# Second-choice expert outputs scaled on the Scalar engine for three of the four units, with the mixing timetable moved to suit

A Trainium2 kernel in raw Bass, reviewed for correctness before it was run.

## The reference

~~~python
import numpy as np
import jax
import jax.numpy as jnp
def _softmax(x, axis=-1):
    return jax.nn.softmax(x, axis=axis)
def _gelu(x):
    return jax.nn.gelu(x, approximate=True)
def _silu(x):
    return jax.nn.silu(x)
def _sigmoid(x):
    return jax.nn.sigmoid(x)
def _layernorm(x, axis=-1, eps=1e-05):
    m = jnp.mean(x, axis=axis, keepdims=True)
    v = jnp.var(x, axis=axis, keepdims=True)
    return (x - m) / jnp.sqrt(v + eps)
def _scatter_add(tgt, idx, src, axis=0):
    return tgt.at[idx].add(src)
def _segment_sum(src, seg, n):
    return jax.ops.segment_sum(src, seg, n)
kernel_name = 'mk_metaformer_d2_conv_nchw512_r4_cc1b7e'
def setup_inputs(seed: int=0):
    np.random.seed(seed)
    _w = jnp.asarray
    def _rec_inputs():
        import jax
        import jax.numpy as jnp
        _gk = jax.random.key(seed)
        x = -7.109e-05 + 0.9999 * jax.random.normal(jax.random.fold_in(_gk, 1), (2, 128, 64, 64), jnp.float32)
        return x
    x = _rec_inputs()
    def _L0_conv_setup():
        import jax, jax.numpy as jnp
        import numpy as np
        B, C, H, W = (2, 128, 64, 64)
        EPS = 1e-05
        def _dwconv(x, k):
            return jax.lax.conv_general_dilated(x, k, window_strides=(1, 1), padding='VALID', dimension_numbers=('NCHW', 'OIHW', 'NCHW'), feature_group_count=x.shape[1])
        def _bn_relu(y, gamma, beta):
            m = jnp.mean(y, axis=(0, 2, 3), keepdims=True)
            v = jnp.var(y, axis=(0, 2, 3), keepdims=True)
            yn = (y - m) * jax.lax.rsqrt(v + EPS)
            return jax.nn.relu(yn * gamma.reshape(1, -1, 1, 1) + beta.reshape(1, -1, 1, 1))
        key = jax.random.key(seed)
        ks = jax.random.split(key, 11)
        inp = {'x': jax.random.normal(ks[0], (B, C, H, W), dtype=jnp.float32), 'w1': jax.random.normal(ks[1], (C, 1, H, 1), dtype=jnp.float32) * 0.05, 'w2': jax.random.normal(ks[2], (C, 1, 1, W), dtype=jnp.float32) * 0.05, 'g1': jax.random.uniform(ks[3], (C,), dtype=jnp.float32) + 0.5, 'b1': jax.random.normal(ks[4], (C,), dtype=jnp.float32) * 0.1, 'g2': jax.random.uniform(ks[5], (C,), dtype=jnp.float32) + 0.5, 'b2': jax.random.normal(ks[6], (C,), dtype=jnp.float32) * 0.1, 'lw1': jax.random.normal(ks[7], (2 * C, C), dtype=jnp.float32) * 0.02, 'lb1': jax.random.normal(ks[8], (2 * C,), dtype=jnp.float32) * 0.02, 'lw2': jax.random.normal(ks[9], (C, 2 * C), dtype=jnp.float32) * 0.02, 'lb2': jax.random.normal(ks[10], (C,), dtype=jnp.float32) * 0.02}
        return inp
    _L0_conv_all = _L0_conv_setup()
    _L0_conv_in = {k: v for k, v in _L0_conv_all.items() if k in ('w1', 'w2', 'g1', 'b1', 'g2', 'b2', 'lw1', 'lb1', 'lw2', 'lb2')}
    del _L0_conv_all
    def _L0_ffn_setup():
        import jax, jax.numpy as jnp
        import numpy as np
        TOP_K = 2
        def _moe_forward(x, Wr, br, W1, b1, W2, b2):
            leading = x.shape[:-1]
            d = x.shape[-1]
            E = Wr.shape[0]
            xf = x.reshape(-1, d)
            N = xf.shape[0]
            logits = xf @ Wr.T + br
            routing = jax.nn.softmax(logits, axis=-1)
            sel_w, sel_idx = jax.lax.top_k(routing, TOP_K)
            sel_w = sel_w / jnp.sum(sel_w, axis=-1, keepdims=True)
            combine = jnp.zeros((N, E), dtype=xf.dtype).at[jnp.arange(N)[:, None], sel_idx].add(sel_w)
            h = jax.nn.gelu(jnp.einsum('nd,edf->enf', xf, W1) + b1[:, None, :])
            y = jnp.einsum('enf,efd->end', h, W2) + b2[:, None, :]
            out = jnp.einsum('ne,end->nd', combine, y)
            return out.reshape(*leading, d)
        key = jax.random.key(seed)
        ks = jax.random.split(key, 7)
        d_model, d_ff, E = (128, 512, 8)
        B, S = (2, 512)
        std = 0.02
        return {'x': jax.random.normal(ks[0], (B, S, d_model), dtype=jnp.float32), 'Wr': jax.random.normal(ks[1], (E, d_model), dtype=jnp.float32) * std, 'br': jnp.zeros((E,), dtype=jnp.float32), 'W1': jax.random.normal(ks[2], (E, d_model, d_ff), dtype=jnp.float32) * (1.0 / np.sqrt(d_model)), 'b1': jnp.zeros((E, d_ff), dtype=jnp.float32), 'W2': jax.random.normal(ks[3], (E, d_ff, d_model), dtype=jnp.float32) * (1.0 / np.sqrt(d_ff)), 'b2': jnp.zeros((E, d_model), dtype=jnp.float32)}
    _L0_ffn_all = _L0_ffn_setup()
    _L0_ffn_in = {k: v for k, v in _L0_ffn_all.items() if k in ('Wr', 'br', 'W1', 'b1', 'W2', 'b2')}
    del _L0_ffn_all
    def _L1_conv_setup():
        import jax, jax.numpy as jnp
        import numpy as np
        KERNELS = (1, 3, 5, 7, 9, 11, 13)
        def _maxpool_same(x, k):
            if k == 1:
                return x
            return jax.lax.reduce_window(x, -jnp.inf, jax.lax.max, window_dimensions=(1, 1, k, k), window_strides=(1, 1, 1, 1), padding='SAME')
        key = jax.random.key(seed)
        k_x, k_w1, k_b1, k_w2, k_b2 = jax.random.split(key, 5)
        b, c, h, w = (8, 128, 16, 16)
        c16 = c // 16
        x = jax.random.normal(k_x, (b, c, h, w), dtype=jnp.float32)
        w1 = jax.random.normal(k_w1, (c16, c), dtype=jnp.float32) * (1.0 / np.sqrt(c))
        b1 = jax.random.normal(k_b1, (c16,), dtype=jnp.float32) * 0.1
        w2 = jax.random.normal(k_w2, (c, c16), dtype=jnp.float32) * (1.0 / np.sqrt(c16))
        b2 = jax.random.uniform(k_b2, (c,), dtype=jnp.float32, minval=0.0, maxval=6.0)
        return {'x': x, 'w1': w1, 'b1': b1, 'w2': w2, 'b2': b2}
    _L1_conv_all = _L1_conv_setup()
    _L1_conv_in = {k: v for k, v in _L1_conv_all.items() if k in ('w1', 'b1', 'w2', 'b2')}
    del _L1_conv_all
    def _L1_ffn_setup():
        import jax, jax.numpy as jnp
        import numpy as np
        TOP_K = 2
        key = jax.random.key(seed)
        ks = jax.random.split(key, 4)
        B, S, D, H, E = (2, 1024, 128, 512, 8)
        scale_in = 1.0 / np.sqrt(D)
        scale_h = 1.0 / np.sqrt(H)
        return {'x': jax.random.normal(ks[0], (B, S, D), dtype=jnp.float32), 'gate_w': jax.random.normal(ks[1], (D, E), dtype=jnp.float32) * scale_in, 'gate_b': jnp.zeros((E,), dtype=jnp.float32), 'w1': jax.random.normal(ks[2], (E, D, H), dtype=jnp.float32) * scale_in, 'b1': jnp.zeros((E, H), dtype=jnp.float32), 'w2': jax.random.normal(ks[3], (E, H, D), dtype=jnp.float32) * scale_h, 'b2': jnp.zeros((E, D), dtype=jnp.float32)}
    _L1_ffn_all = _L1_ffn_setup()
    _L1_ffn_in = {k: v for k, v in _L1_ffn_all.items() if k in ('gate_w', 'gate_b', 'w1', 'b1', 'w2', 'b2')}
    del _L1_ffn_all
    return {'x': x, 'L0_conv_w1': _L0_conv_in['w1'], 'L0_conv_w2': _L0_conv_in['w2'], 'L0_conv_g1': _L0_conv_in['g1'], 'L0_conv_b1': _L0_conv_in['b1'], 'L0_conv_g2': _L0_conv_in['g2'], 'L0_conv_b2': _L0_conv_in['b2'], 'L0_conv_lw1': _L0_conv_in['lw1'], 'L0_conv_lb1': _L0_conv_in['lb1'], 'L0_conv_lw2': _L0_conv_in['lw2'], 'L0_conv_lb2': _L0_conv_in['lb2'], 'L0_ffn_Wr': _L0_ffn_in['Wr'], 'L0_ffn_br': _L0_ffn_in['br'], 'L0_ffn_W1': _L0_ffn_in['W1'], 'L0_ffn_b1': _L0_ffn_in['b1'], 'L0_ffn_W2': _L0_ffn_in['W2'], 'L0_ffn_b2': _L0_ffn_in['b2'], 'L1_conv_w1': _L1_conv_in['w1'], 'L1_conv_b1': _L1_conv_in['b1'], 'L1_conv_w2': _L1_conv_in['w2'], 'L1_conv_b2': _L1_conv_in['b2'], 'L1_ffn_gate_w': _L1_ffn_in['gate_w'], 'L1_ffn_gate_b': _L1_ffn_in['gate_b'], 'L1_ffn_w1': _L1_ffn_in['w1'], 'L1_ffn_b1': _L1_ffn_in['b1'], 'L1_ffn_w2': _L1_ffn_in['w2'], 'L1_ffn_b2': _L1_ffn_in['b2']}
def reference(x, L0_conv_w1, L0_conv_w2, L0_conv_g1, L0_conv_b1, L0_conv_g2, L0_conv_b2, L0_conv_lw1, L0_conv_lb1, L0_conv_lw2, L0_conv_lb2, L0_ffn_Wr, L0_ffn_br, L0_ffn_W1, L0_ffn_b1, L0_ffn_W2, L0_ffn_b2, L1_conv_w1, L1_conv_b1, L1_conv_w2, L1_conv_b2, L1_ffn_gate_w, L1_ffn_gate_b, L1_ffn_w1, L1_ffn_b1, L1_ffn_w2, L1_ffn_b2):
    import jax
    import jax.numpy as jnp
    def _L0_conv_ref(x, w1, w2, g1, b1, g2, b2, lw1, lb1, lw2, lb2):
        import jax, jax.numpy as jnp
        import numpy as np
        B, C, H, W = (2, 128, 64, 64)
        EPS = 1e-05
        def _dwconv(x, k):
            return jax.lax.conv_general_dilated(x, k, window_strides=(1, 1), padding='VALID', dimension_numbers=('NCHW', 'OIHW', 'NCHW'), feature_group_count=x.shape[1])
        def _bn_relu(y, gamma, beta):
            m = jnp.mean(y, axis=(0, 2, 3), keepdims=True)
            v = jnp.var(y, axis=(0, 2, 3), keepdims=True)
            yn = (y - m) * jax.lax.rsqrt(v + EPS)
            return jax.nn.relu(yn * gamma.reshape(1, -1, 1, 1) + beta.reshape(1, -1, 1, 1))
        b, c, h, w = x.shape
        xl1 = _bn_relu(_dwconv(x, w1), g1, b1)
        xl2 = _bn_relu(_dwconv(x, w2), g2, b2)
        dot_cb = jnp.einsum('bck,bck->cb', xl1[:, :, 0, :], xl2[:, :, :, 0])
        num = dot_cb.reshape(b, c)
        num = num @ lw1.T + lb1
        num = num @ lw2.T + lb2
        num = jax.nn.softmax(num, axis=1)
        return x * num[:, :, None, None]
    def _L0_ffn_ref(x, Wr, br, W1, b1, W2, b2):
        import jax, jax.numpy as jnp
        import numpy as np
        TOP_K = 2
        def _moe_forward(x, Wr, br, W1, b1, W2, b2):
            leading = x.shape[:-1]
            d = x.shape[-1]
            E = Wr.shape[0]
            xf = x.reshape(-1, d)
            N = xf.shape[0]
            logits = xf @ Wr.T + br
            routing = jax.nn.softmax(logits, axis=-1)
            sel_w, sel_idx = jax.lax.top_k(routing, TOP_K)
            sel_w = sel_w / jnp.sum(sel_w, axis=-1, keepdims=True)
            combine = jnp.zeros((N, E), dtype=xf.dtype).at[jnp.arange(N)[:, None], sel_idx].add(sel_w)
            h = jax.nn.gelu(jnp.einsum('nd,edf->enf', xf, W1) + b1[:, None, :])
            y = jnp.einsum('enf,efd->end', h, W2) + b2[:, None, :]
            out = jnp.einsum('ne,end->nd', combine, y)
            return out.reshape(*leading, d)
        return _moe_forward(x, Wr, br, W1, b1, W2, b2)
    def _L1_conv_ref(x, w1, b1, w2, b2):
        import jax, jax.numpy as jnp
        import numpy as np
        KERNELS = (1, 3, 5, 7, 9, 11, 13)
        def _maxpool_same(x, k):
            if k == 1:
                return x
            return jax.lax.reduce_window(x, -jnp.inf, jax.lax.max, window_dimensions=(1, 1, k, k), window_strides=(1, 1, 1, 1), padding='SAME')
        b, c, h, w = x.shape
        n_k = len(KERNELS)
        gap = jnp.mean(x, axis=(2, 3))
        hmid = jax.nn.relu(jnp.einsum('bc,ec->be', gap, w1) + b1)
        score = jnp.einsum('be,ce->bc', hmid, w2) + b2
        s = jax.nn.relu(score)
        q_s = jnp.clip(jnp.floor(jax.lax.stop_gradient(s)), 0, n_k - 2).astype(jnp.int32)
        q_b = q_s + 1
        pools = jnp.stack([_maxpool_same(x, k) for k in KERNELS], axis=2)
        s_out = jnp.take_along_axis(pools, q_s[:, :, None, None, None], axis=2)[:, :, 0]
        b_out = jnp.take_along_axis(pools, q_b[:, :, None, None, None], axis=2)[:, :, 0]
        frac_b = (s - q_s.astype(s.dtype))[:, :, None, None]
        frac_s = (q_b.astype(s.dtype) - s)[:, :, None, None]
        return frac_b * b_out + frac_s * s_out + x
    def _L1_ffn_ref(x, gate_w, gate_b, w1, b1, w2, b2):
        import jax, jax.numpy as jnp
        import numpy as np
        TOP_K = 2
        B, S, D = x.shape
        E = gate_w.shape[1]
        flat_x = x.reshape(-1, D)
        gate_logits = flat_x @ gate_w + gate_b
        raw_weights = jax.nn.softmax(gate_logits, axis=-1)
        top_w, top_idx = jax.lax.top_k(raw_weights, TOP_K)
        one_hot = jax.nn.one_hot(top_idx, E, dtype=flat_x.dtype)
        gate_output = (one_hot * top_w[..., None]).sum(axis=-2)
        h = jax.nn.gelu(jnp.einsum('td,edh->teh', flat_x, w1) + b1, approximate=False)
        expert_out = jnp.einsum('teh,ehd->ted', h, w2) + b2
        combined = jnp.einsum('ted,te->td', expert_out, gate_output)
        return combined.reshape(B, S, -1)
    def _gn(v, G=32, eps=1e-05):
        B_, C_, H_, W_ = v.shape
        g = v.reshape(B_, G, C_ // G, H_, W_)
        m = jnp.mean(g, axis=(2, 3, 4), keepdims=True)
        s = jnp.var(g, axis=(2, 3, 4), keepdims=True)
        return ((g - m) / jnp.sqrt(s + eps)).reshape(v.shape)
    def _ln_c(v, eps=1e-06):
        m = jnp.mean(v, axis=1, keepdims=True)
        s = jnp.var(v, axis=1, keepdims=True)
        return (v - m) / jnp.sqrt(s + eps)
    def _ln_t(v, eps=1e-05):
        m = jnp.mean(v, axis=-1, keepdims=True)
        s = jnp.var(v, axis=-1, keepdims=True)
        return (v - m) / jnp.sqrt(s + eps)
    def _to_tokens(v):
        B_, C_, H_, W_ = v.shape
        return v.reshape(B_, C_, H_ * W_).transpose(0, 2, 1)
    def _from_tokens(t, like):
        B_, C_, H_, W_ = like.shape
        return t.transpose(0, 2, 1).reshape(B_, C_, H_, W_)
    x = x + _L0_conv_ref(_ln_c(x), L0_conv_w1, L0_conv_w2, L0_conv_g1, L0_conv_b1, L0_conv_g2, L0_conv_b2, L0_conv_lw1, L0_conv_lb1, L0_conv_lw2, L0_conv_lb2)
    t = _to_tokens(x)
    t = t + _L0_ffn_ref(_ln_t(t), L0_ffn_Wr, L0_ffn_br, L0_ffn_W1, L0_ffn_b1, L0_ffn_W2, L0_ffn_b2)
    x = _from_tokens(t, x)
    x = x + _L1_conv_ref(_ln_c(x), L1_conv_w1, L1_conv_b1, L1_conv_w2, L1_conv_b2)
    t = _to_tokens(x)
    t = t + _L1_ffn_ref(_ln_t(t), L1_ffn_gate_w, L1_ffn_gate_b, L1_ffn_w1, L1_ffn_b1, L1_ffn_w2, L1_ffn_b2)
    x = _from_tokens(t, x)
    return x
_drawn_inputs = setup_inputs
def setup_inputs(seed=0):
    import zlib
    import numpy as np
    out = dict(_drawn_inputs(seed))
    spreads = {'L0_ffn_br': (0.0, 0.1),
     'L0_ffn_b1': (0.0, 0.1),
     'L0_ffn_b2': (0.0, 0.1),
     'L1_ffn_gate_b': (0.0, 0.494),
     'L1_ffn_b1': (0.0, 0.8),
     'L1_ffn_b2': (0.0, 0.555)}
    factors = {'L0_conv_w1': 9.415,
     'L0_conv_w2': 11.219,
     'L0_conv_g1': 3.623,
     'L0_conv_b1': 5.53,
     'L0_conv_g2': 3.778,
     'L0_conv_b2': 21.026,
     'L0_conv_lb1': 64.0,
     'L0_conv_lb2': 40.974,
     'L1_conv_w1': 2.799}
    for name, (base, spread) in spreads.items():
        noise = np.random.default_rng([zlib.crc32(name.encode()), seed]).standard_normal(out[name].shape)
        drawn = base * np.exp(spread * noise) if base else spread * noise
        out[name] = jnp.asarray(drawn.astype(out[name].dtype))
    for name, factor in factors.items():
        out[name] = (out[name] * factor).astype(out[name].dtype)
    return out
~~~

## The kernel before

This version passed the check below.

Parts that the change does not touch are left out, as marked.

~~~python
from contextlib import ExitStack
import numpy as np
import concourse.bass as bass
from concourse import mybir
ALU = mybir.AluOpType
ACT = mybir.ActivationFunctionType
AX = mybir.AxisListType
F32 = mybir.dt.float32
BF16 = mybir.dt.bfloat16
I32 = mybir.dt.int32
U32 = mybir.dt.uint32
P = 128
IMAGES, SIDE = 2, 64
TOKENS = SIDE * SIDE
BLOCKS = TOKENS // P
GROUP = 4
GROUPS = BLOCKS // GROUP
EXPERTS, CHOICES, HIDDEN = 8, 2, 512
CHUNKS = HIDDEN // P
PAIRS = CHOICES * TOKENS
SLOTS = 256
HALVES = SLOTS // P
FULL = -((EXPERTS * P - PAIRS) // SLOTS)
SPLIT = -((2 * FULL - (PAIRS - EXPERTS) // P - EXPERTS) // HALVES)
TILES = FULL + SPLIT
LOADS = FULL + SPLIT * HALVES
EMPTY = 2 * PAIRS
RING = 4
W_RING = 6
QUARTERS = 4
KERNELS = 7
BANDS = 3
SHARED = SIDE * 3 // 4
UNITS = 4
HALF = BLOCKS // 2
BIAS = 2 * HIDDEN
EXPERT = BIAS + CHUNKS + 1
FIRST = 5 * P + 7
LATER = 3 * EXPERTS + 1
ROWS = 3 * P + 1
W_AHEAD = 4
G_AHEAD = 4
RUNS = [(0, 1), (2, 3)]
AFTER_UP, AFTER_DOWN = 0.3, 0.6
def mixing(b, read, state, norm, route, slots, rows, invert):
    u = 2 + b
    steps = [(read, "outputs", b, 0, 1, 2, 3)]
    steps += [(state[q], "mix_state", b, q) for q in range(QUARTERS)]
    steps += [(norm, "mix_norm", b, *range(QUARTERS)), (norm, "mix_score", b), (norm + AFTER_UP, "mix_score_out", b)]
    for half in range(2):
        steps += [(route[half], "route_turn", u, half), (route[half], "route_products", u, half)]
    steps += [(slots, "route_slots", u), (slots, "route_exp", u)]
    steps += [(rows[q], "route_rows", u, q) for q in range(QUARTERS)]
    steps += [(invert[i], "route_invert", u, *divmod(i, 2)) for i in range(2 * CHOICES)]
    return steps + [(rows[-1], "route_store", u)]
WHEN = [
    [(4, "route_turn", 1, 0), (6, "route_turn", 1, 1), (8, "route_products", 1, 0), (10, "route_products", 1, 1),
     (13, "route_exp", 1), (13.3, "route_slots", 1), (20, "route_invert", 1, 0, 0), (21, "route_invert", 1, 0, 1),
     (23, "route_invert", 1, 1, 0), (24, "route_invert", 1, 1, 1), (26, "route_store", 1)],
    mixing(0, read=3, state=(6, 7, 7.6, 8), norm=11, route=(28.6, 29.3), slots=32, rows=(31, 32.6, 33, 34),
           invert=(35.6, 36.6, 37, 38)),
    mixing(1, read=0, state=(2, 2.6, 3, 4), norm=5, route=(23.6, 24.3), slots=26.6, rows=(26, 27, 27.6, 28),
           invert=(29, 30, 30.6, 31)),
    [(8, "outputs", 2, 0), (10, "outputs", 2, 1), (12, "outputs", 2, 2), (14, "outputs", 2, 3),
     (24, "last_store", 0), (TILES + 2, "outputs", 3, *range(GROUPS)), (TILES + 2, "last_store", 1)],
]
class Count:
    def __init__(self, sem, eng):
        self.sem, self.eng, self.n = sem, eng, 0
    def step(self, ins=None):
        self.n += 1
        if ins is not None:
            ins.then_inc(self.sem, 1)
    def wait(self, back=0):
        self.eng.wait_ge(self.sem, self.n - back)
class Tile:
    def __init__(self, unit, j):
        self.s = unit * TILES + j
        run = next(r for r in RUNS if unit in r)
        self.first, self.last = run[0] * TILES, (run[-1] + 1) * TILES - 1
    def at(self, d=0):
        return divmod(self.s + d, TILES)
    def has(self, d=0):
        return self.first <= self.s + d <= self.last
    def old(self, d):
        return self.s + d >= 0
    def done(self, d=0, per=1, part=None):
        return (self.s + d) * per + (per if part is None else part)
    def slot(self, n, d=0):
        return (self.s + d) % n
    def landed(self, d=0, each=1):
        return ((self.s + d) // RING + 1) * 16 * each
    def parts(self, d=0):
        return HALVES if self.at(d)[1] >= FULL else 1
    def load(self, h=0, d=0):
        unit, at = self.at(d)
        return unit * LOADS + (at if at < FULL else FULL + HALVES * (at - FULL) + h)
def columns(t, d=0):
    n = t.parts(d)
    return [(h, slice(h * SLOTS // n, (h + 1) * SLOTS // n)) for h in range(n)]
def tile_of_load(n):
    unit, i = divmod(n, LOADS)
    return unit * TILES + (i if i < FULL else FULL + (i - FULL) // HALVES)
def tile_steps(unit, step, between):
    extra = 2 * ends_run(unit)
    def insert(at):
        if round(at, 1) in between:
            between[round(at, 1)]()
    for j in range(TILES + extra):
        insert(j)
        step(Tile(unit, j), lambda part, j=j: insert(j + part))
    if extra:
        insert(TILES + extra)
# ... lines 114 to 117 left out
def plan(u, **work):
    found = {}
    for at, name, *args in WHEN[u]:
        if name in work:
            at = round(at, 1)
            before = found.get(at)
            found[at] = (lambda before=before, f=work[name], args=args: (before and before(), f(*args)))
    return found
def build(nc, x, experts, first, later, rows, out):
    with ExitStack() as ctx:
        def sb(name, shape, dt=F32):
            return ctx.enter_context(nc.sbuf_tensor(name, shape, dt))
        def ps(name, shape, dt=F32):
            return ctx.enter_context(nc.psum_tensor(name, shape, dt))
        def sem(name):
            return ctx.enter_context(nc.semaphore(name))
        xn_rows = [nc.dram_tensor(f"xn_rows{u}", [TOKENS, P], F32).ap() for u in range(UNITS)]
        y_rows = [nc.dram_tensor(f"y_rows{u}", [PAIRS, P], F32).ap() for u in range(UNITS)]
        state = [sb(f"state{b}", [P, TOKENS]) for b in range(IMAGES)]
        tok = [sb(f"tok{b}", [P, BLOCKS, P]) for b in range(IMAGES)]
        work = [sb(f"work{i}", [P, TOKENS]) for i in range(3)]
        tok_flat = [t[:].rearrange("p t c -> p (t c)") for t in tok]
        work_tok = [w[:].rearrange("p (t c) -> p t c", t=BLOCKS) for w in work]
        ident = sb("ident", [P, P])
# ... lines 142 to 217 left out
        def one_hots(u, k):
            lanes = shared if k == 0 else hT if u == 0 else work[1]
            blocks = hot_blocks if k == 0 else work[2]
            if lanes is hT:
                lanes = hT[:].rearrange("p a c s -> p (a c s)")
            return (lanes[:, 0:P * BLOCKS // 2].bitcast(BF16).rearrange("p (g q t) -> p g q t", g=GROUPS, t=GROUP),
                    blocks[:, 0:TILES * HALVES * BLOCKS].bitcast(BF16)
                    .rearrange("p (g a q t) -> p g a q t", a=2, g=GROUPS, t=GROUP))
        xT_ps = ps("xT_ps", [P, 512])
        h_ps = [ps(f"h_ps{i}", [P, 2, SLOTS]) for i in range(2)]
# ... lines 228 to 248 left out
        s_xn = sem("normalised_rows_ready")
        s_xn_st = [sem(f"normalised_rows_stored{u}") for u in range(UNITS)]
        s_experts = sem("tile_experts_ready")
        s_rows = sem("tile_rows_ready")
        s_hot = sem("one_hots_ready")
        s_hot_used = sem("one_hots_used")
        s_gath = [sem(f"gathered{i}") for i in range(RING)]
        s_w = [sem(f"weights_loaded{i}") for i in range(W_RING)]
        s_xt_ps = sem("x_turned")
        s_xt_sb = sem("x_turned_copied")
        s_h_ps = sem("hidden_made")
        s_h_sb = sem("hidden_activated")
        s_y_ps = sem("expert_out_made")
        s_y_sb = sem("expert_out_copied")
        s_yr_ps = sem("out_rows_turned")
        s_yr_sb = sem("out_rows_copied")
        s_scat = [sem(f"scattered{i}") for i in range(RING)]
        s_buf = sem("work_buffers_free")
        s_y_in = [[sem(f"outputs{u}_piece{q}_loaded") for q in range(GROUPS if u == UNITS - 1 else QUARTERS)]
                  for u in range(UNITS)]
        s_shared = sem("last_outputs_times_shares")
        s_done = sem("output_stored")
        PARAMETERS = 3
        IDENT, CONSTS = 2, 17
        BANKS = (4 * GROUPS + 1 + 5) + UNITS * (GROUPS + 2) + IMAGES * (2 * GROUPS + 2)
        def quarter(q):
            return slice(q * BLOCKS // QUARTERS, (q + 1) * BLOCKS // QUARTERS)
        def pieces(u):
            return GROUPS if u == UNITS - 1 else QUARTERS
        def piece(u, q):
            return slice(q * BLOCKS // pieces(u), (q + 1) * BLOCKS // pieces(u))
        def combined(u):
            return IMAGES * GROUPS // 2 + 2 * IMAGES * GROUPS + (u - IMAGES) * GROUPS
        def groups_of(*quarters):
            return [g for q in quarters for g in range(q * GROUPS // QUARTERS, (q + 1) * GROUPS // QUARTERS)]
        def banks_read(eng, n):
            for i in range(2):
                eng.wait_ge(s_freed[i], (n + 1 - i) // 2 + 1)
        block = ctx.enter_context(nc.Block())
        @block.sync
        def _(sp):
            loads = [0]
            def load_weights(upto):
                while loads[0] < upto:
                    n = loads[0]
                    unit, i = divmod(n, LOADS)
                    layer, b = divmod(unit, IMAGES)
                    if i == 0:
                        sp.wait_ge(s_experts, unit + 1)
                    if n >= W_RING:
                        sp.wait_ge(s_y_sb, tile_of_load(n - W_RING) + 1)
                    e = sp.value_load(tile_expert[b][0:1, bass.ds(i, 1)], min_val=0, max_val=EXPERTS - 1)
                    w = n % W_RING
                    sp.dma_start(expert[:, w, :], experts[layer, bass.ds(e, 1)].rearrange("a p n -> (a p) n")) \
                        .then_inc(s_w[w], 16)
                    loads[0] += 1
            def store_normalised(u):
                for q in range(QUARTERS):
                    sp.wait_ge(s_xn, u * QUARTERS + q + 1)
                    sp.dma_start(xn_rows[u].rearrange("(p t) c -> p t c", t=BLOCKS)[:, quarter(q), :],
                                 work_tok[0][:, quarter(q), :]).then_inc(s_xn_st[u], 16)
            def load_outputs(u, *quarters):
                if quarters[0] == 0:
# ... lines 312 to 315 left out
                for q in quarters:
                    for k in range(CHOICES):
                        sp.dma_start(work_tok[1 + k][:, piece(u, q), :],
                                     y_rows[u].rearrange("(k p t) c -> k p t c", k=CHOICES, t=BLOCKS)[k][:, piece(u, q), :]) \
                            .then_inc(s_y_in[u][q], 16)
            def store_image(b):
                u = UNITS - IMAGES + b
                for q in range(pieces(u)):
                    sp.wait_ge(s_ln, combined(u) + (q + 1) * GROUPS // pieces(u))
                    sp.dma_start(out[b][:, piece(u, q), :], tok[b][:, piece(u, q), :]).then_inc(s_done, 16)
            def weights(u):
                end = LOADS * (next(r[-1] for r in RUNS if u in r) + 1)
                def step(t, mid):
                    if t.has():
                        load_weights(min(end, t.load(t.parts() - 1) + 1 + W_AHEAD))
                tile_steps(u, step, plan(u, route_store=store_normalised, outputs=load_outputs, last_store=store_image))
            for b in range(IMAGES):
                for q in range(2):
                    h = TOKENS // 2
                    sp.dma_start(state[b][:, q * h:(q + 1) * h],
                                 x[b].rearrange("c h w -> c (h w)")[:, q * h:(q + 1) * h]).then_inc(s_x[b][q], 16)
            sp.dma_start(shared[:, 0:FIRST], first).then_inc(s_par, 16)
            sp.dma_start(par[:], later).then_inc(s_par, 16)
            sp.dma_start(par_e[:], rows).then_inc(s_par, 16)
            store_normalised(0)
            for u in range(UNITS):
                weights(u)
            sp.wait_ge(s_done, 16 * sum(pieces(u) for u in range(UNITS - IMAGES, UNITS)))
        @block.gpsimd
        def _(pool):
# ... lines 346 to 358 left out
            pool.memset(resets[:, :, 0:1], 0.0).then_inc(s_const, 1)
            pool.iota(lane[:], [[1, P], [0, GROUP]], base=0, channel_multiplier=0, **big).then_inc(s_const, 1)
            pool.iota(block_no[:], [[1, TILES * HALVES], [0, GROUP]], base=0, channel_multiplier=0, **big).then_inc(s_const, 1)
            pool.iota(seat_no[:, 0:FULL], [[HALVES, FULL]], base=0, channel_multiplier=0, **big).then_inc(s_const, 1)
            pool.iota(seat_no[:, FULL:LOADS], [[1, LOADS - FULL]], base=HALVES * FULL, channel_multiplier=0, **big) \
                .then_inc(s_const, 1)
            pool.memset(unit_step[:], 1.0).then_inc(s_const, 1)
            pool.iota(row_hi[:], [[TOKENS, CHOICES]], base=0, channel_multiplier=BLOCKS, **big).then_inc(s_const, 1)
            pool.iota(row_lo[:], [[1, BLOCKS]], base=1, channel_multiplier=0, **big).then_inc(s_const, 1)
            pool.iota(rank_no[:], [[-1, EXPERTS]], base=EXPERTS, channel_multiplier=0, **big).then_inc(s_const, 1)
# ... lines 369 to 396 left out
            for u in range(UNITS):
                if begins_run(u):
                    pool.wait_ge(s_rows, u + 1)
                    pool.wait_ge(s_xn_st[u], 16 * QUARTERS)
                    for d in range(G_AHEAD):
                        gather(Tile(u, 0), d)
                def step(t, mid):
                    if t.has(G_AHEAD):
                        if t.at(G_AHEAD) == (u + 1, 0):
                            pool.wait_ge(s_rows, u + 2)
                            pool.wait_ge(s_xn_st[u + 1], 16 * QUARTERS)
                        gather(t, G_AHEAD)
                    if t.has(-2):
# ... lines 410 to 412 left out
        def _(act):
            turned = Count(s_turned, act)
            def next_bank():
                s = turned.n % 2
                turned.step()
                turned.wait()
                return s, turn_ps[:, s, :]
            def to_tokens(b, *parts):
                for g in [g for part in parts for g in range(part * GROUPS // 2, (part + 1) * GROUPS // 2)]:
                    s, bank = next_bank()
                    act.activation(tok[b][:, g * GROUP:(g + 1) * GROUP, :], bank.rearrange("p (t c) -> p t c", t=GROUP),
                                   ACT.Copy).then_inc(s_freed[s], 1)
            def copy_group(dst, g, sums=None):
                s, bank = next_bank()
                more = {} if sums is None else dict(accum_out=sums[:, g:g + 1])
                act.activation(dst[:, g * 512:(g + 1) * 512], bank, ACT.Copy, **more).then_inc(s_freed[s], 1)
            def to_channels(dst, *parts, sums=None):
                for g in groups_of(*parts):
                    copy_group(dst, g, sums)
            def copy_x(t, d):
# ... lines 433 to 457 left out
                                         bias=expert[:, t.load(h, d) % W_RING, EXPERT - 1:EXPERT])
                ins.then_inc(s_y_sb, 1)
            def copy_rows(t, d):
                s = t.slot(RING, d)
                if t.old(d - RING):
                    act.wait_ge(s_scat[s], t.landed(d - RING, HALVES))
                act.wait_ge(s_yr_ps, t.done(d))
                act.activation(yr[:, s, :, :], yr_ps[:, 0:HALVES, :], ACT.Copy).then_inc(s_yr_sb, 1)
            def route_exp(u):
                act.wait_ge(s_exp_in, 2 + u)
                act.activation(prob[:], za[:], ACT.Exp).then_inc(s_exp, 1)
                turned.n += 2
            def route_turn(u, *parts):
                to_tokens(u % IMAGES, *parts)
            def route_rows(u, *parts):
                if parts[0] == 0:
                    if u:
                        act.wait_ge(s_xn_st[u - 1], 16 * QUARTERS)
                    act.wait_ge(s_stats, IMAGES + u + 1)
                for part in parts:
                    for t in range(BLOCKS)[quarter(part)]:
                        ins = act.activation(work_tok[0][:, t, :], tok[u % IMAGES][:, t, :], ACT.Identity,
                                             bias=shift[:, t:t + 1], scale=rstd[:, t:t + 1])
                    ins.then_inc(s_xn, 1)
            def mix_state(b, *parts):
                to_channels(state[b], *parts)
            def mix_norm(b, *parts):
                to_channels(work[1], *parts, sums=gap_parts)
            def mix_score(b):
                turned.n += 2
            def last_products():
                u = UNITS - 1
                for q in range(pieces(u)):
                    act.wait_ge(s_y_in[u][q], 16 * CHOICES)
                    for t in range(BLOCKS)[piece(u, q)]:
                        ins = act.activation(work_tok[CHOICES][:, t, :], work_tok[CHOICES][:, t, :], ACT.Copy,
                                             scale=share[u % IMAGES][:, CHOICES - 1, t:t + 1])
                    ins.then_inc(s_shared, 1)
            def tiles(u):
                if begins_run(u):
                    copy_x(Tile(u, 0), 0)
                def step(t, mid):
                    if t.has(1):
                        copy_x(t, 1)
                    if t.has(0):
                        activate(t)
                    mid(AFTER_UP)
                    if t.has(-1):
                        copy_y(t, -1)
                    mid(AFTER_DOWN)
                    if t.has(-2):
                        copy_rows(t, -2)
                tile_steps(u, step, plan(u, route_turn=route_turn, route_exp=route_exp, mix_state=mix_state, mix_norm=mix_norm,
                                              route_rows=route_rows, mix_score=mix_score))
            for b in range(IMAGES):
                to_tokens(b, 0, 1)
            for b in range(IMAGES):
                act.wait_ge(s_stats, b + 1)
                for g in range(GROUPS + 1):
                    if g < GROUPS:
                        if g % 2:
                            for t in range(g * GROUP, (g + 1) * GROUP):
                                ins = act.activation(tok[b][:, t, :], tok[b][:, t, :], ACT.Identity,
                                                     bias=first_shift[b][:, t:t + 1], scale=first_rstd[b][:, t:t + 1])
                            ins.then_inc(s_ln_odd, 1)
                    if g:
                        copy_group(work[b], g - 1)
            turned.n += 1
            act.wait_ge(s_exp_in, 1)
            act.activation(soft[:, 1, :], soft[:, 0, :], ACT.Exp, bias=soft_s[:, 1:2], accum_out=soft_s[:, 2:3]) \
                .then_inc(s_exp, 1)
            turned.n += 5
            route_turn(0, 0, 1)
            route_exp(0)
            route_rows(0, *range(QUARTERS))
            for u in range(UNITS):
                tiles(u)
            last_products()
            assert turned.n == BANKS
        @block.tensor
        def _(pe):
            used = [0]
            def use():
                n = used[0]
                used[0] += 1
                pe.wait_ge(s_freed[n % 2], n // 2 + 1)
                return turn_ps[:, n % 2, :]
            def turn_blocks(source, group, to_tokens=True):
                bank = use()
                for k in range(GROUP):
                    t = group * GROUP + k
                    mm = pe.transpose(bank[:, k * P:(k + 1) * P], source(t), ident[:])
                mm.then_inc(s_turned, 1)
            def channel(b):
                return lambda t: state[b][:, t * P:(t + 1) * P]
            def route_turn(u, *parts):
                for part in parts:
                    pe.wait_ge(s_state, 2 * u + 1 + part)
                    for g in range(part * GROUPS // 2, (part + 1) * GROUPS // 2):
                        turn_blocks(channel(u % IMAGES), g)
            def route_products(u, *parts):
                layer, b = divmod(u, IMAGES)
                if parts[0] == 0:
                    pe.wait_ge(s_acc_free, 2 * u + 1)
                for t in [t for part in parts for t in range(part * BLOCKS // 2, (part + 1) * BLOCKS // 2)]:
                    mm = pe.matmul(acc_ps[:, t * EXPERTS:(t + 1) * EXPERTS], channel(b)(t), routerT[:, layer, :],
                                   start=True, stop=True)
                if parts[-1] == 1:
                    mm.then_inc(s_acc, 1)
            def route_slots(u):
# ... lines 568 to 572 left out
            def route_invert(u, k, half):
                pe.wait_ge(s_acc_free, 2 * u + 2)
                n = TILES * HALVES
                pe.wait_ge(s_hot, (u * CHOICES + k) * 2 + half + 1)
                hot_lane, hot_block = one_hots(u, k)
                for t in range(half * HALF, (half + 1) * HALF):
                    mm = pe.matmul(acc_ps[:, 0:2 * n], hot_lane[:, t // GROUP, :, t % GROUP],
                                   hot_block[:, t // GROUP, :, :, t % GROUP]
                                   .rearrange("p a q -> p (a q)"), start=(k == 0 and t == 0),
                                   stop=(k == CHOICES - 1 and t == BLOCKS - 1))
                mm.then_inc(s_hot_used, 1)
            ready = [0]
# ... lines 585 to 594 left out
            def up(t):
                pe.wait_ge(s_xt_sb, t.done())
                for h in range(t.parts()):
                    pe.wait_ge(s_w[t.load(h) % W_RING], (t.load(h) // W_RING + 1) * 16)
                for c in range(CHUNKS):
                    if c % 2 == 0 and t.old(-1):
                        pe.wait_ge(s_h_sb, t.done(-1, 2, c // 2 + 1))
                    for h, cols in columns(t):
# ... lines 603 to 617 left out
            def turn_y(t, d):
# ... lines 619 to 624 left out
                mm.then_inc(s_yr_ps, 1)
            def mix_state(b, *parts):
                turn_back(lambda t: tok[b][:, t, :], groups_of(*parts))
            def mix_norm(b, *parts):
                turn_back(lambda t: work_tok[0][:, t, :], groups_of(*parts))
            def mix_score(b):
                wait_ready()
                bank = use()
# ... lines 633 to 637 left out
            def tiles(u):
                if begins_run(u):
                    turn_x(Tile(u, 0), 0)
                def step(t, mid):
                    if t.has(1):
                        turn_x(t, 1)
# ... lines 644 to 655 left out
            ln = [0]
            def turn_back(source, groups=range(GROUPS)):
                for g in groups:
                    ln[0] += 1
# ... lines 660 to 717 left out
        def _(dve):
# ... lines 719 to 721 left out
            def op(ins):
                own.step(ins)
                own.wait()
            def read():
                bank = turned.n % 2
                turned.step()
# ... lines 728 to 750 left out
            def to_tokens(b):
# ... lines 752 to 757 left out
                op(ins)
            def to_channels(groups=GROUPS):
                turned.n += groups
                banks_read(dve, turned.n)
            def normalise(src, dst):
                for g in range(GROUPS):
# ... lines 764 to 766 left out
                    groups.step(ins)
            def bc(ap, shape):
                return ap.to_broadcast(shape)
            for i in range(2):
# ... lines 771 to 848 left out
            def gate(b):
                for half in halves():
                    dve.scalar_tensor_tensor(state[b][:, half], work[b][:, half], gates[:, 2, b:b + 1],
                                             state[b][:, half], ALU.mult, ALU.add).then_inc(s_state, 1)
            def one_hot(k):
                op(dve.tensor_reduce(top[:, 1, :], zb[:], AX.X, ALU.max))
                op(dve.tensor_tensor(chosen[:, k, :, :].rearrange("p e t -> p t e"), zb[:],
                                     bc(top[:, 1, :].unsqueeze(2), [P, BLOCKS, EXPERTS]), ALU.is_equal))
            def route(u):
                layer, b = divmod(u, IMAGES)
                hot = u % 2
# ... lines 860 to 862 left out
                if u:
                    dve.wait_ge(s_xn, u * QUARTERS)
                token_stats(1e-5)
                set_shift()
# ... lines 867 to 912 left out
                def tile_experts():
# ... lines 914 to 923 left out
                    dve.sem_inc(s_experts, 1)
                pair = work[2][:, 0:CHOICES * EXPERTS * BLOCKS].rearrange("p (k e t) -> p k e t", k=CHOICES, e=EXPERTS)
                op(dve.tensor_tensor(pair, chosen[:], bc(upto[:].unsqueeze(1), [P, CHOICES, EXPERTS, BLOCKS]), ALU.mult))
                op(dve.tensor_reduce(place[:], pair.rearrange("p k e t -> p k t e"), AX.X, ALU.add))
                op(dve.tensor_copy(place_i[:, 0, :, :], place[:]))
# ... lines 929 to 932 left out
                n = TILES * HALVES
                for k in range(CHOICES):
                    hot_lane, hot_block = one_hots(u, k)
                    for half in range(2):
                        gs = slice(half * GROUPS // 2, (half + 1) * GROUPS // 2)
                        def by_group(row):
                            return row.rearrange("p (g t) -> p g t", t=GROUP)[:, gs, :].unsqueeze(2)
                        lanes, blocks = [P, GROUPS // 2, P, GROUP], [P, GROUPS // 2, n, GROUP]
                        dve.tensor_tensor(hot_lane[:, gs, :, :], bc(lane[:].unsqueeze(1), lanes),
                                          bc(by_group(place_b[:, 0, k, :]), lanes), ALU.is_equal)
# ... lines 943 to 948 left out
                tile_experts()
                dve.wait_ge(s_hot_used, (u + 1) * CHOICES * 2)
                if layer:
                    dve.sem_inc(s_buf, 1)
# ... lines 953 to 957 left out
                op(dve.tensor_copy(tile_rows[hot][:, :, 1, :], rows_f[:, 0, :].rearrange("p (j h) -> p j h", h=HALVES)))
                op(dve.tensor_scalar(rows_f[:, 1, :], rows_f[:, 0, :], float(TOKENS), -float(TOKENS), ALU.is_ge, ALU.mult))
                op(dve.tensor_tensor(rows_f[:, 1, :], rows_f[:, 1, :], rows_f[:, 0, :], ALU.add))
                op(dve.tensor_scalar(tile_rows[hot][:, :, 0, :], rows_f[:, 1, :].rearrange("p (j h) -> p j h", h=HALVES),
                                     float(TOKENS - 1), None, ALU.min))
                dve.sem_inc(s_rows, 1)
                dve.wait_ge(s_exp, u + 2)
                op(dve.tensor_reduce(top[:, 2, :], prob[:], AX.X, ALU.add))
                op(dve.reciprocal(top[:, 2, :], top[:, 2, :]))
                op(dve.tensor_tensor(prob[:], prob[:], bc(top[:, 2, :].unsqueeze(2), full), ALU.mult))
                for k in range(CHOICES):
                    op(dve.tensor_tensor(za[:], prob[:], chosen[:, k, :, :].rearrange("p e t -> p t e"), ALU.mult))
                    op(dve.tensor_reduce(share[b][:, k, :], za[:], AX.X, ALU.add))
                if layer == 0:
                    op(dve.tensor_tensor(top[:, 3, :], share[b][:, 0, :], share[b][:, 1, :], ALU.add))
                    op(dve.reciprocal(top[:, 3, :], top[:, 3, :]))
                    op(dve.tensor_tensor(share[b][:], share[b][:], bc(top[:, 3, :].unsqueeze(1), [P, CHOICES, BLOCKS]),
                                         ALU.mult))
                if u == 1:
                    dve.wait_ge(s_xn_st[0], 16 * QUARTERS)
                    for q in range(QUARTERS):
                        for t in range(BLOCKS)[quarter(q)]:
                            ins = dve.tensor_scalar(work_tok[0][:, t, :], tok[b][:, t, :], mean[:, t:t + 1],
                                                    rstd[:, t:t + 1], ALU.subtract, ALU.mult)
                        ins.then_inc(s_xn, 1)
            def combine(u):
                b = u % IMAGES
                for q in range(pieces(u)):
                    dve.wait_ge(s_y_in[u][q], 16 * CHOICES)
                    for k in range(CHOICES):
                        if k == CHOICES - 1 and u == UNITS - 1:
                            dve.wait_ge(s_shared, q + 1)
                            ap = tok[b][:, piece(u, q), :]
                            groups.step(dve.tensor_tensor(ap, ap, work_tok[1 + k][:, piece(u, q), :], ALU.add))
                            continue
                        for t in range(BLOCKS)[piece(u, q)]:
                            ins = dve.scalar_tensor_tensor(tok[b][:, t, :], work_tok[1 + k][:, t, :],
                                                           share[b][:, k, t:t + 1], tok[b][:, t, :], ALU.mult, ALU.add)
                            if k == CHOICES - 1 and t % GROUP == GROUP - 1:
                                groups.step(ins)
                        if k < CHOICES - 1:
                            op(ins)
                groups.wait()
            def mix(b):
                for t in range(BLOCKS):
                    ins = dve.bn_stats(stats[:, t, :], tok[b][:, t, :])
                op(ins)
                dve.wait_ge(s_xn_st[1 + b], 16 * QUARTERS)
                token_stats(1e-6)
                normalise(tok[b], work_tok[0])
                turned.n += 2 * GROUPS
                banks_read(dve, turned.n)
                op(dve.tensor_reduce(gap[:], gap_parts[:], AX.X, ALU.add))
                dve.tensor_scalar(gap[:], gap[:], 1.0 / TOKENS, None, ALU.mult).then_inc(s_ready, 1)
                pool_in = work[1][:].rearrange("p (h w) -> p h w", h=SIDE)
                across = work[2][:].rearrange("p (h w) -> p h w", h=SIDE)
                last, edge = SIDE - 1, SIDE - 2
                def bands(low, high, n=BANDS):
                    edges = [low + i * (high - low) // n for i in range(n + 1)]
                    return [slice(a, b) for a, b in zip(edges, edges[1:])]
                def grow_across(low=0, high=SIDE, n=BANDS):
                    for r in bands(low, high, n):
                        dve.tensor_tensor(across[:, r, 1:last], pool_in[:, r, 0:edge], pool_in[:, r, 2:SIDE], ALU.max)
                    op(dve.tensor_copy(across[:, low:high, 0:SIDE:last], pool_in[:, low:high, 1:last:edge - 1]))
                def grow_down(low=0, high=SIDE, n=BANDS):
                    for r in bands(max(low, 1), min(high, last), n):
                        ins = dve.tensor_tensor(pool_in[:, r, :], across[:, r.start - 1:r.stop - 1, :],
                                                across[:, r.start + 1:r.stop + 1, :], ALU.max)
                    rows = slice(0 if low == 0 else last, SIDE if high == SIDE else 1, last)
                    inner = slice(1 if low == 0 else edge, last if high == SIDE else 2, edge - 1)
                    op(dve.tensor_copy(pool_in[:, rows, :], across[:, inner, :]))
                def with_centre(to):
                    for r in bands(0, SIDE):
                        ins = dve.tensor_tensor(to[:, r, :], across[:, r, :], pool_in[:, r, :], ALU.max)
                    op(ins)
                def add_weighted(k, low=0, high=SIDE, n=BANDS):
                    for r in bands(low, high, n):
                        part = slice(r.start * SIDE, r.stop * SIDE)
                        ins = dve.scalar_tensor_tensor(state[b][:, part], work[1][:, part], mix_hot[:, 0, k:k + 1],
                                                       state[b][:, part], ALU.mult, ALU.add)
                    return ins
                bank = read()
                op(dve.tensor_scalar(mix_h[:], bank[0:EXPERTS, 0:1], mix_b1, 0.0, ALU.add, ALU.max))
                dve.sem_inc(s_freed[(turned.n - 1) % 2], 1)
                dve.sem_inc(s_ready, 1)
                grow_across()
                bank = read()
                op(dve.tensor_scalar(mix_s[:, 0:1], bank[:, 0:1], mix_b2, 0.0, ALU.add, ALU.max))
                dve.sem_inc(s_freed[(turned.n - 1) % 2], 1)
# ... lines 1047 to 1082 left out
LAYERS = [("L0_ffn_W1", "L0_ffn_b1", "L0_ffn_W2", "L0_ffn_b2"), ("L1_ffn_w1", "L1_ffn_b1", "L1_ffn_w2", "L1_ffn_b2")]
def laid_out(inputs):
# ... lines 1085 to 1096 left out
    later = np.concatenate([np.tile(a["L0_ffn_br"][None], (P, 1)), np.tile(a["L1_ffn_gate_b"][None], (P, 1)),
# ... lines 1098 to 1100 left out
def kernel(**inputs):
# ... lines 1102 to 1105 left out
    for name, a in laid_out(inputs).items():
        a = np.ascontiguousarray(a)
        arrays[f"in_{name}"] = a
        args[name] = nc.dram_tensor(f"in_{name}", a.shape, mybir.dt.from_np(a.dtype), kind="ExternalInput").ap()
    out = nc.dram_tensor("out_0", (IMAGES, P, BLOCKS, P), F32, kind="ExternalOutput").ap()
# ... lines 1111 to 1115 left out
~~~

## The change

In the combine step, each token's two expert outputs are weighted by their shares and added to the token state. The multiply for the second choice moves from the Vector engine to the Scalar engine for both layer-0 units, as the last unit already did, so the Vector engine needs only one plain add per group of four blocks. `s_shared` now counts these products across units, with `products(u, q)` giving the value to wait for. The timetable of `mixing` gains a "scaled" step one tile before each "mix_state", and the early mixing steps move forward to use the time saved.

~~~diff
--- before.py
+++ after.py
@@ -44,9 +44,10 @@
 AFTER_UP, AFTER_DOWN = 0.3, 0.6
 def mixing(b, read, state, norm, route, slots, rows, invert):
     u = 2 + b
     steps = [(read, "outputs", b, 0, 1, 2, 3)]
-    steps += [(state[q], "mix_state", b, q) for q in range(QUARTERS)]
+    for q in range(QUARTERS):
+        steps += [(state[q], "scaled", b, q), (state[q] + 1, "mix_state", b, q)]
     steps += [(norm, "mix_norm", b, *range(QUARTERS)), (norm, "mix_score", b), (norm + AFTER_UP, "mix_score_out", b)]
     for half in range(2):
         steps += [(route[half], "route_turn", u, half), (route[half], "route_products", u, half)]
     steps += [(slots, "route_slots", u), (slots, "route_exp", u)]
@@ -56,11 +57,11 @@
 WHEN = [
     [(4, "route_turn", 1, 0), (6, "route_turn", 1, 1), (8, "route_products", 1, 0), (10, "route_products", 1, 1),
      (13, "route_exp", 1), (13.3, "route_slots", 1), (20, "route_invert", 1, 0, 0), (21, "route_invert", 1, 0, 1),
      (23, "route_invert", 1, 1, 0), (24, "route_invert", 1, 1, 1), (26, "route_store", 1)],
-    mixing(0, read=3, state=(6, 7, 7.6, 8), norm=11, route=(28.6, 29.3), slots=32, rows=(31, 32.6, 33, 34),
+    mixing(0, read=3, state=(5, 5.6, 6, 7), norm=10.6, route=(28.6, 29.3), slots=32, rows=(31, 32.6, 33, 34),
            invert=(35.6, 36.6, 37, 38)),
-    mixing(1, read=0, state=(2, 2.6, 3, 4), norm=5, route=(23.6, 24.3), slots=26.6, rows=(26, 27, 27.6, 28),
+    mixing(1, read=0, state=(1, 1.6, 2, 2.6), norm=5, route=(23.6, 24.3), slots=26.6, rows=(26, 27, 27.6, 28),
            invert=(29, 30, 30.6, 31)),
     [(8, "outputs", 2, 0), (10, "outputs", 2, 1), (12, "outputs", 2, 2), (14, "outputs", 2, 3),
      (24, "last_store", 0), (TILES + 2, "outputs", 3, *range(GROUPS)), (TILES + 2, "last_store", 1)],
 ]
@@ -276,8 +277,10 @@
         def pieces(u):
             return GROUPS if u == UNITS - 1 else QUARTERS
         def piece(u, q):
             return slice(q * BLOCKS // pieces(u), (q + 1) * BLOCKS // pieces(u))
+        def products(u, q):
+            return {0: 0, 1: QUARTERS, UNITS - 1: 2 * QUARTERS}[u] + q + 1
         def combined(u):
             return IMAGES * GROUPS // 2 + 2 * IMAGES * GROUPS + (u - IMAGES) * GROUPS
         def groups_of(*quarters):
             return [g for q in quarters for g in range(q * GROUPS // QUARTERS, (q + 1) * GROUPS // QUARTERS)]
@@ -484,11 +487,10 @@
             def mix_norm(b, *parts):
                 to_channels(work[1], *parts, sums=gap_parts)
             def mix_score(b):
                 turned.n += 2
-            def last_products():
-                u = UNITS - 1
-                for q in range(pieces(u)):
+            def scaled(u, *parts):
+                for q in parts:
                     act.wait_ge(s_y_in[u][q], 16 * CHOICES)
                     for t in range(BLOCKS)[piece(u, q)]:
                         ins = act.activation(work_tok[CHOICES][:, t, :], work_tok[CHOICES][:, t, :], ACT.Copy,
                                              scale=share[u % IMAGES][:, CHOICES - 1, t:t + 1])
@@ -507,9 +509,9 @@
                     mid(AFTER_DOWN)
                     if t.has(-2):
                         copy_rows(t, -2)
                 tile_steps(u, step, plan(u, route_turn=route_turn, route_exp=route_exp, mix_state=mix_state, mix_norm=mix_norm,
-                                              route_rows=route_rows, mix_score=mix_score))
+                                              route_rows=route_rows, mix_score=mix_score, scaled=scaled))
             for b in range(IMAGES):
                 to_tokens(b, 0, 1)
             for b in range(IMAGES):
                 act.wait_ge(s_stats, b + 1)
@@ -531,9 +533,9 @@
             route_exp(0)
             route_rows(0, *range(QUARTERS))
             for u in range(UNITS):
                 tiles(u)
-            last_products()
+            scaled(UNITS - 1, *range(pieces(UNITS - 1)))
             assert turned.n == BANKS
         @block.tensor
         def _(pe):
             used = [0]
@@ -984,12 +986,14 @@
                 b = u % IMAGES
                 for q in range(pieces(u)):
                     dve.wait_ge(s_y_in[u][q], 16 * CHOICES)
                     for k in range(CHOICES):
-                        if k == CHOICES - 1 and u == UNITS - 1:
-                            dve.wait_ge(s_shared, q + 1)
-                            ap = tok[b][:, piece(u, q), :]
-                            groups.step(dve.tensor_tensor(ap, ap, work_tok[1 + k][:, piece(u, q), :], ALU.add))
+                        if k == CHOICES - 1 and u != IMAGES:
+                            dve.wait_ge(s_shared, products(u, q))
+                            part = piece(u, q)
+                            for t in range(part.start, part.stop, GROUP):
+                                ap = tok[b][:, t:t + GROUP, :]
+                                groups.step(dve.tensor_tensor(ap, ap, work_tok[1 + k][:, t:t + GROUP, :], ALU.add))
                             continue
                         for t in range(BLOCKS)[piece(u, q)]:
                             ins = dve.scalar_tensor_tensor(tok[b][:, t, :], work_tok[1 + k][:, t, :],
                                                            share[b][:, k, t:t + 1], tok[b][:, t, :], ALU.mult, ALU.add)
~~~

## The check

The check is the build for the chip, then a run in the instruction-level simulator with its race detector on. The run must end, and the outputs must be finite and agree with the reference within bounds. The ways it can end:

A. it passes
B. a data race: two accesses to the same memory (SBUF, PSUM or DRAM) that nothing orders, a PSUM bank conflict among them
C. a semaphore race: a wait that different increments can meet, or an increment or clear that is not ordered with a wait and can change what the wait sees
D. deadlock or hang: instructions wait on each other for ever, whether the build finds the cycle, the simulator stops, or the run times out
E. NaN or inf turns up in an output or on the way
F. wrong values: finite, but they differ from the reference by more than the check allows
G. a read of memory that was never written or still holds another tile's data, or an access out of bounds
H. the build refuses the kernel: no space, an operand or instruction that the hardware rules do not allow, or a check of the builder such as low-precision accumulation
I. the chip stops the program with an error

## The review, before the run

**`s_shared` counts.** ACT increments once per piece: 4 in `scaled(0)`, 4 in `scaled(1)` and 8 in the last call, 16 in all. `products` gives 1..4, 5..8 and 9..16. ACT alone increments, DVE alone waits, and both go in the order of units 0, 1, 3. Safe.

**`work[2]`.** The load lands before ACT touches it (`act.wait_ge(s_y_in[u][q], 16 * CHOICES)`). ACT scales in place, and DVE reads after `dve.wait_ge(s_shared, products(u, q))`. DVE's later reuse as `across` and `pair` follows all four waits. Safe.

**`share`.** `share[0]` is written in `route(0)`, before DVE's `s_rows` increment for unit 1, and ACT reads it at step 5 of unit 1. `share[1]` precedes the `s_xn` increments under `if u == 1`, on which unit 1's gathers depend. The overwrites in `route(2)` and `route(3)` follow DVE's `s_shared` waits. Safe.

**`tok` and group counts.** A quarter holds 8 blocks, and `range(part.start, part.stop, GROUP)` makes two `groups.step` calls, as before. For unit 3 a piece is 4 blocks and makes one. The first choice ends with `op(ins)`, so the add reads finished data. `combined(u)` stays right. Shapes and dtypes match; two fp32 roundings are harmless.

**ACT order.** At key 6 of unit 1 the list order runs `mix_state` 0 and then `scaled` 2; at key 7, `mix_state` 2 and then `scaled` 3. In unit 2 the keys 2 and 2.6 behave alike. Each `mix_state` needs only an earlier `scaled`, so there is no cycle here.

**Timetable keys: the least trusted place.** `plan` stores each job under a rounded key, and `tile_steps` runs a job only if `insert` is called with exactly that key: `if round(at, 1) in between`. The calls come at `j` and at `j + part`, with `mid(AFTER_UP)` and `mid(AFTER_DOWN)` giving 0.3 and 0.6. Every key in the old table ends in .0, .3 or .6.

- The new `state` keys are 5, 5.6, 6, 7 and 1, 1.6, 2, 2.6. With one added they give 6, 6.6, 7, 8 and 2, 2.6, 3, 3.6. All are reachable.
- `mixing(0, ...)` now has `norm=10.6`. "mix_norm" and "mix_score" at 10.6 are reachable.
- "mix_score_out" sits at `norm + AFTER_UP`, which is 10.9. It was 11.3 before. No visible call reaches .9, and nothing checks that every planned entry ran.
- `mixing(1, ...)` keeps `norm=5`, so its 5.3 is reachable.

The PE step body is partly left out, but only two such offsets are defined and ACT uses just these two. ACT's plan has no "mix_score_out", so the job belongs to PE: the second scoring product of image 0. PE would therefore never issue it.

**Consequence.** In `mix(0)`, DVE does the first `read()`, raises `s_ready`, runs `grow_across()` and calls `read()` again. That second read expects one more `s_turned` increment. PE's next use of the turn banks is `route_turn(2, 0)` at 28.6, which first does `pe.wait_ge(s_state, 2 * u + 1 + part)`, that is 5. DVE raises `s_state` for unit 2 only after pooling in `mix(0)`, beyond the read at which it is stuck. PE waits for DVE and DVE waits for PE. ACT then stops at `turned.wait()` in its own `route_turn`.

ACT's `assert turned.n == BANKS` does not catch this, because ACT's `mix_score` adds 2 unconditionally. If the hidden end of the PE block holds a like assertion on `used[0]`, the count would be one short and the build would stop first. No shown line settles that.

Chances: A 0.07, B 0.03, C 0.01, D 0.56, E 0.01, F 0.03, G 0.01, H 0.27, I 0.01.

Forecast: D.

## The result

The version deadlocked.

~~~text
DeadlockException: Deadlock detected!
simulate(): machine quiescent with 10 timeline(s) still parked — deadlock:
  core 0 I-10114: parked on SemWait { wait: SyncWait { sync_type: semaphore, id: 115, ant_name: Some("state_for_tensor"), wait_mode: sem_ge_imm, wait_value: Some(5), wait_reg: None }, receive_overhead_ns: 12 }
  core 0 I-1256: parked on SemWait { wait: SyncWait { sync_type: semaphore, id: 145, ant_name: Some("expert_out_copied"), wait_mode: sem_ge_imm, wait_value: Some(65), wait_reg: None }, receive_overhead_ns: 0 }
  core 0 I-13570: parked on SemWait { wait: SyncWait { sync_type: semaphore, id: 107, ant_name: Some("turn_bank_filled"), wait_mode: sem_ge_imm, wait_value: Some(76), wait_reg: None }, receive_overhead_ns: 7 }
  core 0 I-13572: parked on DeviceAcquire { device: Engine { engine: DVE, component: WAIT_STAGE }, role: OTHER, parts: DeviceParts { mask: 65535, mode: 0 } }
  core 0 I-3943: parked on SemWait { wait: SyncWait { sync_type: semaphore, id: 147, ant_name: Some("out_rows_copied"), wait_mode: sem_ge_imm, wait_value: Some(63), wait_reg: None }, receive_overhead_ns: 8 }
  core 0 I-6349: parked on SemWait { wait: SyncWait { sync_type: semaphore, id: 107, ant_name: Some("turn_bank_filled"), wait_mode: sem_ge_imm, wait_value: Some(77), wait_reg: None }, receive_overhead_ns: 8 }
  core 0 I-6351: parked on DeviceAcquire { device: Engine { engine: Activation, component: WAIT_STAGE }, role: OTHER, parts: DeviceParts { mask: 65535, mode: 0 } }
  core 0 I-6353: parked on DeviceAcquire { device: Engine { engine: Activation, component: WAIT_STAGE }, role: OTHER, parts: DeviceParts { mask: 65535, mode: 0 } }
  core 0 I-6355: parked on DeviceAcquire { device: Engine { engine: Activation, component: WAIT_STAGE }, role: OTHER, parts: DeviceParts { mask: 65535, mode: 0 } }
  core 0 I-6357: parked on DeviceAcquire { device: Engine { engine: Activation, component: WAIT_STAGE }, role: OTHER, parts: DeviceParts { mask: 65535, mode: 0 } }
  Core 0: PE waits for DVE, DVE waits for PE.
  Core 0: PE is stuck at I-10114 (EventSemaphore, just before kernel.py:551): state_for_tensor (Sem115) is 4 and must be >= 5. DVE I-13677 (TensorScalarPtr, kernel.py:1040) would add 1, but comes 78 instructions after I-13570, where DVE is stuck; 3 more instructions would add to it.
  Core 0: DVE is stuck at I-13570 (TensorScalarPtr, kernel.py:1049): turn_bank_filled (Sem107) is 75 and must be >= 76. PE I-10118 (Matmult, kernel.py:551) would add 1, but comes 4 instructions after I-10114, where PE is stuck; 37 more instructions would add to it.
[cut]
~~~

## The repair

A later version passed the same check. Against the failing version:

~~~diff
--- before.py
+++ after.py
@@ -52,19 +52,19 @@
         steps += [(route[half], "route_turn", u, half), (route[half], "route_products", u, half)]
     steps += [(slots, "route_slots", u), (slots, "route_exp", u)]
     steps += [(rows[q], "route_rows", u, q) for q in range(QUARTERS)]
     steps += [(invert[i], "route_invert", u, *divmod(i, 2)) for i in range(2 * CHOICES)]
     return steps + [(rows[-1], "route_store", u)]
 WHEN = [
     [(4, "route_turn", 1, 0), (6, "route_turn", 1, 1), (8, "route_products", 1, 0), (10, "route_products", 1, 1),
      (13, "route_exp", 1), (13.3, "route_slots", 1), (20, "route_invert", 1, 0, 0), (21, "route_invert", 1, 0, 1),
      (23, "route_invert", 1, 1, 0), (24, "route_invert", 1, 1, 1), (26, "route_store", 1)],
-    mixing(0, read=3, state=(5, 5.6, 6, 7), norm=10.6, route=(28.6, 29.3), slots=32, rows=(31, 32.6, 33, 34),
+    mixing(0, read=3, state=(5, 5.6, 6, 7), norm=11, route=(28.6, 29.3), slots=32, rows=(31, 32.6, 33, 34),
            invert=(35.6, 36.6, 37, 38)),
     mixing(1, read=0, state=(1, 1.6, 2, 2.6), norm=5, route=(23.6, 24.3), slots=26.6, rows=(26, 27, 27.6, 28),
            invert=(29, 30, 30.6, 31)),
     [(8, "outputs", 2, 0), (10, "outputs", 2, 1), (12, "outputs", 2, 2), (14, "outputs", 2, 3),
      (24, "last_store", 0), (TILES + 2, "outputs", 3, *range(GROUPS)), (TILES + 2, "last_store", 1)],
 ]
 class Count:
     def __init__(self, sem, eng):
         self.sem, self.eng, self.n = sem, eng, 0
~~~

## Why

**The fault.** The planner runs a job only at a key that its loop visits. `plan` stores each job under `at = round(at, 1)`. `tile_steps` runs it only when `insert` meets that key exactly: `if round(at, 1) in between`. The visited keys are the whole step number and that number plus the offsets given to `mid`. `AFTER_UP, AFTER_DOWN = 0.3, 0.6` are the two offsets defined, and ACT's step uses just these. Any other key is dropped in silence.

The change set `norm=10.6` in `mixing(0, ...)`. "mix_norm" and "mix_score" sit at `norm`, and 10.6 is visited. "mix_score_out" sits at `norm + AFTER_UP`, which became 10.9. No step visits 10.9, so PE's program lacks the second scoring product of image 0. With the earlier `norm=11` the key was 11.3, which is visited.

**The number 76.** With `GROUPS` equal to 8, `BANKS` gives the count of turn-bank fills:
- The opening takes 4·8 + 1 + 5 = 38.
- Routing of units 0 and 1 takes 8 + 2 each, which makes 58.
- Mixing of image 0 takes 2·8 + 2 = 18, which makes 76.

The last two of those 18 are the scoring products, so the second is fill 76. The tool shows `turn_bank_filled` at 75, with DVE waiting for 76.

**Code order on each engine.**
- DVE, in `mix(0)`, passes the first `bank = read()`, runs `grow_across()` and stops at the instruction after the second `read()` (I-13570). The increment of `state_for_tensor` (I-13677) comes 78 instructions later.
- PE, past the place of the missing job, comes to `pe.wait_ge(s_state, 2 * u + 1 + part)` in `route_turn(2, 0)`. With u = 2 and part = 0 this asks for 5, and the semaphore is 4 (I-10114). PE's next fill (I-10118) comes four instructions after that wait.

So DVE waits for a fill that PE holds behind its own wait, and PE waits for an increment that DVE holds behind its own. ACT is a follower. `mix_score` adds 2 to `turned.n` whether or not PE issued both products, so ACT's next fill is number 77, the value in the message. This is also why `assert turned.n == BANKS` did not object. The waits on `expert_out_copied` and `out_rows_copied` look like results of the same stop; the cut message does not trace them.

**The repair.** Its only line restores `norm=11`. The job lands on 11.3, PE issues fill 76, and DVE goes on to raise `s_state`. This cures the fault in this kernel, because the missing instruction is back in the program. All the rest of the change stayed and passed: `scaled`, `products`, the grouped add, and the earlier `state` keys of both images. None of it had a part in the deadlock.

The repair leaves the planner as it was. A check at the end of `tile_steps` that every planned key was visited would turn the silent drop into a build error (not run).

**Not settled.** PE's step body is partly left out, so its own `mid` calls are inferred from the two offsets, the missing fill and the repair. Even without the state wait, PE's bank count would have been one behind the readers' from there on; the run stopped before that could show.

## On a chip

It would hang on a chip too, because PE's instruction stream lacks the product that DVE's semaphore wait needs, and PE's next fill stands behind a wait that only DVE can satisfy. This rests on the code and on the Trainium skill's page "Debugging Trainium Hangs", which names an unsatisfiable set of semaphore waits among the causes of a hang. No chip run is shown.

## The review in hindsight

The review named both the cause and the letter. The step that decided it was the list of every new key against the keys that `tile_steps` can visit, with derived keys worked out too: "'mix_score_out' sits at `norm + AFTER_UP`, which is 10.9." A check of the literal `norm=10.6` alone would have passed, since .6 is a visited offset.

It then followed the missing job through PE, DVE and ACT and foretold the wait value 5 on `s_state`, which the tool printed. It also saw why ACT's bank assertion stays quiet.

The 0.27 for H stood for a possible like assertion on `used[0]` in left-out lines; the build went through, so none stopped it. The fill number was not counted out. The terms of `BANKS` would have given 76 before any run, but the forecast did not need it.

## What to carry to other kernels

When a timetable is matched by exact key, list the keys that the loop really visits, then test every entry against them, including keys made by adding an offset to another entry. Here 10.6 was visited, and 10.6 plus 0.3 was not. An entry that never matches can remove an instruction without any message. Its consumer may then wait for ever, as here, or be released by a later increment of the same semaphore and read the wrong data. A counter that one engine advances on behalf of another does not show that the other engine issued the work, so an assertion on it proves little.
